# Sharing the construction of the node one-hots for the picked chunks between the Vector and Scalar engines

A Trainium2 kernel in raw Bass, reviewed for correctness before it was run.

## The reference

~~~python
import numpy as np
import jax
import jax.numpy as jnp
def _softmax(x, axis=-1):
    return jax.nn.softmax(x, axis=axis)
def _gelu(x):
    return jax.nn.gelu(x, approximate=True)
def _silu(x):
    return jax.nn.silu(x)
def _sigmoid(x):
    return jax.nn.sigmoid(x)
def _layernorm(x, axis=-1, eps=1e-05):
    m = jnp.mean(x, axis=axis, keepdims=True)
    v = jnp.var(x, axis=axis, keepdims=True)
    return (x - m) / jnp.sqrt(v + eps)
def _scatter_add(tgt, idx, src, axis=0):
    return tgt.at[idx].add(src)
def _segment_sum(src, seg, n):
    return jax.ops.segment_sum(src, seg, n)
kernel_name = 'mk_gnn_resnorm_d1_gnn_r8_aac23d'
def setup_inputs(seed: int=0):
    np.random.seed(seed)
    _w = jnp.asarray
    def _rec_inputs():
        import jax
        import jax.numpy as jnp
        _gk = jax.random.key(seed)
        x = -0.0005121 + 1.001 * jax.random.normal(jax.random.fold_in(_gk, 1), (6250, 64), jnp.float32)
        src = jax.random.randint(jax.random.fold_in(_gk, 2), (200000,), 0, 6250, jnp.int32)
        dst = jax.random.randint(jax.random.fold_in(_gk, 3), (200000,), 0, 6250, jnp.int32)
        _o = jnp.argsort(dst, stable=True)
        src = src[_o]
        dst = dst[_o]
        edge_attr_64 = 0.000135552 + 1.00015 * jax.random.normal(jax.random.fold_in(_gk, 11), (200000, 64), jnp.float32)
        edge_weight = jax.random.uniform(jax.random.fold_in(_gk, 13), (200000,), jnp.float32, 0.0, 0.999998)
        return (x, src, dst, edge_attr_64, edge_weight)
    x, src, dst, edge_attr_64, edge_weight = _rec_inputs()
    def _L0_gnn_setup():
        import jax, jax.numpy as jnp
        import numpy as np
        N = 6250
        E = 100000
        DIN = 64
        DOUT = 64
        K = 5
        def _mixed(x, weights, edge_weights, edge_attr, Wgcn, bgcn, Wsage_s, Wsage_n, bsage, gin_eps, Wgin, bgin, Wgc1, Wgc2, bgc, Wedge, bedge, src, dst):
            n = x.shape[0]
            seg = lambda v: jax.ops.segment_sum(v, dst, num_segments=n)
            xs = x[src]
            deg_w = jnp.maximum(seg(edge_weights), 1.0)
            deg_c = jnp.maximum(seg(jnp.ones_like(edge_weights)), 1.0)
            norm = edge_weights / jnp.sqrt(deg_w[src] * deg_w[dst])
            gcn = seg(norm[:, None] * xs) @ Wgcn + bgcn
            sage = x @ Wsage_s + seg(xs) / deg_c[:, None] @ Wsage_n + bsage
            agg_w = seg(edge_weights[:, None] * xs)
            gin = ((1.0 + gin_eps) * x + agg_w) @ Wgin + bgin
            gconv = x @ Wgc1 + agg_w @ Wgc2 + bgc
            eop = seg(edge_weights[:, None] * jax.nn.relu(xs + edge_attr)) @ Wedge + bedge
            ops = jnp.stack([gcn, sage, gin, gconv, eop])
            return jnp.einsum('k,knd->nd', weights, ops)
        key = jax.random.key(seed)
        ks = jax.random.split(key, 18)
        s = 1.0 / np.sqrt(DIN)
        f32 = jnp.float32
        return {'x': jax.random.normal(ks[0], (N, DIN), f32), 'weights': jax.random.uniform(ks[1], (K,), f32), 'edge_weights': jax.random.uniform(ks[2], (E,), f32), 'edge_attr': jax.random.normal(ks[3], (E, DIN), f32), 'Wgcn': jax.random.normal(ks[4], (DIN, DOUT), f32) * s, 'bgcn': jnp.zeros((DOUT,), f32), 'Wsage_s': jax.random.normal(ks[5], (DIN, DOUT), f32) * s, 'Wsage_n': jax.random.normal(ks[6], (DIN, DOUT), f32) * s, 'bsage': jnp.zeros((DOUT,), f32), 'gin_eps': jnp.zeros((), f32), 'Wgin': jax.random.normal(ks[7], (DIN, DOUT), f32) * s, 'bgin': jnp.zeros((DOUT,), f32), 'Wgc1': jax.random.normal(ks[8], (DIN, DOUT), f32) * s, 'Wgc2': jax.random.normal(ks[9], (DIN, DOUT), f32) * s, 'bgc': jnp.zeros((DOUT,), f32), 'Wedge': jax.random.normal(ks[10], (DIN, DOUT), f32) * s, 'bedge': jnp.zeros((DOUT,), f32), 'edge_index': jax.random.randint(ks[11], (2, E), 0, N), 'with_linear': 0}
    _L0_gnn_all = _L0_gnn_setup()
    _L0_gnn_in = {k: v for k, v in _L0_gnn_all.items() if k in ('weights', 'Wgcn', 'bgcn', 'Wsage_s', 'Wsage_n', 'bsage', 'gin_eps', 'Wgin', 'bgin', 'Wgc1', 'Wgc2', 'bgc', 'Wedge', 'bedge')}
    del _L0_gnn_all
    return {'x': x, 'src': src, 'dst': dst, 'edge_attr_64': edge_attr_64, 'edge_weight': edge_weight, 'L0_gnn_weights': _L0_gnn_in['weights'], 'L0_gnn_Wgcn': _L0_gnn_in['Wgcn'], 'L0_gnn_bgcn': _L0_gnn_in['bgcn'], 'L0_gnn_Wsage_s': _L0_gnn_in['Wsage_s'], 'L0_gnn_Wsage_n': _L0_gnn_in['Wsage_n'], 'L0_gnn_bsage': _L0_gnn_in['bsage'], 'L0_gnn_gin_eps': _L0_gnn_in['gin_eps'], 'L0_gnn_Wgin': _L0_gnn_in['Wgin'], 'L0_gnn_bgin': _L0_gnn_in['bgin'], 'L0_gnn_Wgc1': _L0_gnn_in['Wgc1'], 'L0_gnn_Wgc2': _L0_gnn_in['Wgc2'], 'L0_gnn_bgc': _L0_gnn_in['bgc'], 'L0_gnn_Wedge': _L0_gnn_in['Wedge'], 'L0_gnn_bedge': _L0_gnn_in['bedge']}
def reference(x, src, dst, edge_attr_64, edge_weight, L0_gnn_weights, L0_gnn_Wgcn, L0_gnn_bgcn, L0_gnn_Wsage_s, L0_gnn_Wsage_n, L0_gnn_bsage, L0_gnn_gin_eps, L0_gnn_Wgin, L0_gnn_bgin, L0_gnn_Wgc1, L0_gnn_Wgc2, L0_gnn_bgc, L0_gnn_Wedge, L0_gnn_bedge):
    import jax
    import jax.numpy as jnp
    def _L0_gnn_ref(x, weights, edge_weights, edge_attr, Wgcn, bgcn, Wsage_s, Wsage_n, bsage, gin_eps, Wgin, bgin, Wgc1, Wgc2, bgc, Wedge, bedge, edge_index, with_linear):
        import jax, jax.numpy as jnp
        import numpy as np
        N = 6250
        E = 100000
        DIN = 64
        DOUT = 64
        K = 5
        def _mixed(x, weights, edge_weights, edge_attr, Wgcn, bgcn, Wsage_s, Wsage_n, bsage, gin_eps, Wgin, bgin, Wgc1, Wgc2, bgc, Wedge, bedge, src, dst):
            n = x.shape[0]
            seg = lambda v: jax.ops.segment_sum(v, dst, num_segments=n)
            xs = x[src]
            deg_w = jnp.maximum(seg(edge_weights), 1.0)
            deg_c = jnp.maximum(seg(jnp.ones_like(edge_weights)), 1.0)
            norm = edge_weights / jnp.sqrt(deg_w[src] * deg_w[dst])
            gcn = seg(norm[:, None] * xs) @ Wgcn + bgcn
            sage = x @ Wsage_s + seg(xs) / deg_c[:, None] @ Wsage_n + bsage
            agg_w = seg(edge_weights[:, None] * xs)
            gin = ((1.0 + gin_eps) * x + agg_w) @ Wgin + bgin
            gconv = x @ Wgc1 + agg_w @ Wgc2 + bgc
            eop = seg(edge_weights[:, None] * jax.nn.relu(xs + edge_attr)) @ Wedge + bedge
            ops = jnp.stack([gcn, sage, gin, gconv, eop])
            return jnp.einsum('k,knd->nd', weights, ops)
        src, dst = (edge_index[0], edge_index[1])
        return _mixed(x, weights, edge_weights, edge_attr, Wgcn, bgcn, Wsage_s, Wsage_n, bsage, gin_eps, Wgin, bgin, Wgc1, Wgc2, bgc, Wedge, bedge, src, dst)
    edge_index = jnp.stack([src, dst])
    x = _layernorm(x + _L0_gnn_ref(x, L0_gnn_weights, edge_weight, edge_attr_64, L0_gnn_Wgcn, L0_gnn_bgcn, L0_gnn_Wsage_s, L0_gnn_Wsage_n, L0_gnn_bsage, L0_gnn_gin_eps, L0_gnn_Wgin, L0_gnn_bgin, L0_gnn_Wgc1, L0_gnn_Wgc2, L0_gnn_bgc, L0_gnn_Wedge, L0_gnn_bedge, edge_index, 0), axis=-1)
    return x
_drawn_inputs = setup_inputs
def setup_inputs(seed=0):
    import zlib
    import numpy as np
    out = dict(_drawn_inputs(seed))
    spreads = {'L0_gnn_bgcn': (0.0, 2.0),
     'L0_gnn_bsage': (0.0, 2.0),
     'L0_gnn_bgin': (0.0, 0.396),
     'L0_gnn_bgc': (0.0, 0.627),
     'L0_gnn_bedge': (0.0, 0.8)}
    factors = {'L0_gnn_Wgcn': 64.0, 'L0_gnn_Wsage_s': 8.0, 'L0_gnn_Wsage_n': 45.703}
    for name, (base, spread) in spreads.items():
        noise = np.random.default_rng([zlib.crc32(name.encode()), seed]).standard_normal(out[name].shape)
        drawn = base * np.exp(spread * noise) if base else spread * noise
        out[name] = jnp.asarray(drawn.astype(out[name].dtype))
    for name, factor in factors.items():
        out[name] = (out[name] * factor).astype(out[name].dtype)
    return out
~~~

## The kernel before

This version passed the check below.

Parts that the change does not touch are left out, as marked.

~~~python
from contextlib import ExitStack
import concourse.bass as bass
import numpy as np
from concourse import mybir
F32 = mybir.dt.float32
F32R = mybir.dt.float32r
BF16 = mybir.dt.bfloat16
F16 = mybir.dt.float16
I32 = mybir.dt.int32
U32 = mybir.dt.uint32
ALU = mybir.AluOpType
ACT = mybir.ActivationFunctionType
AX = mybir.AxisListType
P = 128
N, D = 6250, 64
E = 200000
TILES = 8
CHUNK = P * TILES
CHUNKS = -(-E // CHUNK)
LAST_START = E - CHUNK
LAST_OLD = (CHUNKS - 1) * CHUNK - LAST_START
UNROLL = 4
ACCS = 4
LAG = 4
STEPS = CHUNKS // UNROLL
EARLY = 16
PICKED = 32
HEAD = 3
PACED = 5
BASE = EARLY + PICKED
LATE = CHUNKS - BASE
LATE_STEPS = LATE // UNROLL
EARLY_STEPS = -(-EARLY // UNROLL)
WINDOW = 40
WINDOWS = -(-N // WINDOW)
NT = -(-N // P)
NPAD = P * NT
SUMS = NPAD + WINDOW
TROW = D + 4
BLOCK = D + TROW
PART = D + 2
TOP_BITS = -(1 << 12)
BITS = WINDOW.bit_length()
SHIFTED = NT + NT
PAD = 1 << (BITS - 1)
TURNS = 8
TURN = 4
FAR = 1.0e6
EPS = 1e-5
GROUP = 7
NODE_TILES = 4
NODE_GROUPS = -(-NT // NODE_TILES)
SPLIT = 7
SLOTS = 4
HALF = TILES // 2
UNITS = 2 * PICKED
TURN_CHUNKS = 2
TURN_STEPS = TURN_CHUNKS * SLOTS // UNROLL
ROUNDS = PICKED // TURN_CHUNKS
PLAIN = 1
ROUND = 1.5 * 2.0 ** 23
assert CHUNKS == STEPS * UNROLL and EARLY % UNROLL == 0 and SLOTS == HALF and ACCS == UNROLL == LAG and NT >= WINDOW and NT % GROUP == 0 and 2 * PAD > WINDOW
assert EARLY % 2 == 0 and TURN_CHUNKS == 2 and BASE <= P and NPAD // SPLIT < 2048
assert 2 * (EARLY - 1 - PACED) - 1 <= 2 * WINDOW // TURN
assert BASE % UNROLL == 0 and SPLIT * SPLIT == NT and LATE_STEPS == EARLY_STEPS + ROUNDS * TURN_STEPS + PLAIN and TURN_CHUNKS * SLOTS % UNROLL == 0 and TURNS == 2 * TURN and 2 * WINDOW % TURN == 0
def build(nc, x, src, dst, edge_attr, edge_weight, mix, Wgcn, bgcn, Wsage_s, Wsage_n, bsage,
          gin_eps, Wgin, bgin, Wgc1, Wgc2, bgc, Wedge, bedge, out):
    ctx = ExitStack()
    with ctx:
        def sb(name, shape, dt=F32):
            return ctx.enter_context(nc.sbuf_tensor(name, shape, dt))
        def pb(name, shape):
            return ctx.enter_context(nc.psum_tensor(name, shape, F32))
        def sem(name):
            return ctx.enter_context(nc.semaphore(name))
        table = nc.dram_tensor("node_table", [NPAD, TROW], F32, kind="Internal").ap()
        key_rows = nc.dram_tensor("key_rows", [PICKED * CHUNK], F16, kind="Internal").ap()
        degree_rows = nc.dram_tensor("degree_rows", [2, NPAD], F32, kind="Internal").ap()
        LOW, HIGH = P, CHUNKS - P
# ... lines 80 to 88 left out
        FEATS, HOTS = UNROLL * TILES * BLOCK, UNROLL * TILES * 3 * WINDOW
# ... lines 90 to 138 left out
        inv_root = root_part[:, 0:NT]
        inv_count = sb("inv_count", [P, NT])
        table_sb = sums[:, 1, 0:NT * TROW].rearrange("p (t d) -> p t d", d=TROW)
        table_hi, table_lo = (sb(name, [P, NT, PART], F32R) for name in ("table_hi", "table_lo"))
        top = ring[:, FEATS:FEATS + NT * PART].rearrange("p (t d) -> p t d", d=PART)
        assert NT * TROW <= SUMS and NT * PART <= HOTS
        early_at = -(-nc.sbuf_base // 32) * 32
        early_flat = sb("early_x", [P, EARLY * TILES * D])
        early_x = early_flat[:, :].rearrange("p (c j d) -> p c j d", c=EARLY, d=D)
        row_far = early_flat[:, EARLY * TILES * D - CHUNK:EARLY * TILES * D]
        assert EARLY * TILES * D - CHUNK >= HEAD * TILES * D
        ids = sb("ids", [P, SPLIT])
        e_digit, key_flat = (scratch[:, k * PICKED * TILES:(k + 1) * PICKED * TILES] for k in range(2))
        key_bias = sb("key_bias", [P, 3])
        digit_hot = sb("digit_hot", [P, PICKED * TILES, SPLIT], BF16)
        HOT = SPLIT * P
        at_hots = HEAD * TILES * D
        assert at_hots + HALF * HOT <= EARLY * TILES * D
        node_hot = nc.alloc_sbuf_tensor_at("node_hot", [P, HALF, SPLIT, P], F32R, offset=early_at + 4 * at_hots)
        root_src = sb("root_src", [P, TILES])
        low_src = sb("low_src", [P, TILES])
        sizes = (2 * TILES * D, TILES * D, TILES * 3 * WINDOW, CHUNK, TILES * NT)
        ends = np.cumsum(sizes).tolist()
        sizes_g = (2 * HALF * BLOCK, 2 * HALF * D, HALF * 3 * WINDOW, 2 * SPLIT * PART, CHUNK)
        early = sb("early", [P, max(ends[-1], sum(sizes_g), TURNS * CHUNK // 2)])
        feat_e, attr_e, hot_e, high_e, low_e = (early[:, b - n:b] for b, n in zip(ends, sizes))
# ... lines 165 to 170 left out
        attr_g = attr_g.rearrange("p (s j d) -> p s j d", s=2, d=D)
        hot_g = hot_g.rearrange("p (j k n) -> p j k n", j=HALF, k=3)
        key_all = key_all.bitcast(F16)
        keys_of = [key_all[:, k * CHUNK:(k + 1) * CHUNK].rearrange("p (j e) -> p j e", e=P) for k in range(TURN_CHUNKS)]
        picks = picks.rearrange("p (s c b) -> p s c b", s=2, b=SPLIT)[:, :, 0:D + 1]
        kept = early[:, 0:TURNS * CHUNK // 2].bitcast(BF16).rearrange("p (k e) -> p k e", k=TURNS)
# ... lines 177 to 219 left out
        OUT_BANKS = 4
# ... lines 221 to 249 left out
        relu_ready = sem("relu_ready")
        chunk_product = sem("chunk_product")
        early_idx_loaded, early_gathered = sem("early_idx_loaded"), sem("early_gathered")
        src_all_loaded, attr_e_loaded = sem("src_all_loaded"), sem("attr_e_loaded")
        distance_ready, high_ready = sem("distance_ready"), sem("high_ready")
        roots_product, early_chain, early_copied = sem("roots_product"), sem("early_chain"), sem("early_copied")
        early_summed, early_hots_ready = sem("early_summed"), sem("early_hots_ready")
        early_relu_ready, early_product, early_added = sem("early_relu_ready"), sem("early_product"), sem("early_added")
        added = sem("added")
        key_ready, key_stored = sem("key_ready"), sem("key_stored")
        key_loaded = [sem(f"key_loaded{k}") for k in range(TURN_CHUNKS)]
        key_bias_set, key_row_step = sem("key_bias_set"), sem("key_row_step")
        node_hot_made, picked = sem("node_hot_made"), sem("picked")
        pick_taken, pick_summed = sem("pick_taken"), sem("pick_summed")
        attr_g_loaded = [sem(f"attr_g_loaded{half}") for half in range(2)]
        summed_g, relu_g, hots_g_ready = sem("summed_g"), sem("relu_g"), sem("hots_g_ready")
        product_g, added_g = sem("product_g"), sem("added_g")
        weights_mixed = sem("weights_mixed")
        out_product, straightened, scaled_down = sem("out_product"), sem("straightened"), sem("scaled_down")
        centred, squared, var_ready, root_ready = sem("centred"), sem("squared"), sem("var_ready"), sem("root_ready")
        out_ready, stored = sem("out_ready"), sem("stored")
        FLIPS = 3 * 2 * (TILES // 4)
        DST_FLIPS = FLIPS // 3
        GROUPS = NT // GROUP
        SIGNS = 2 * (WINDOW + 1)
        SIGN_TURNS, WEIGHT_TURNS = -(-SIGNS // TURN), 2 * WINDOW // TURN
# ... lines 276 to 301 left out
        ROWS_LOADED = 4 * 16
# ... lines 303 to 309 left out
        X_LOADED = 3 * 16
        @block.sync
        def _(sp):
# ... lines 313 to 317 left out
            for of, to in node_rows(x, table_sb[:, :, 0:D]):
                sp.dma_start(to, of).then_inc(x_loaded, 16)
            sp.wait_ge(key_row_step, 3)
            sp.dma_start(key_rows.rearrange("(c e) -> c e", e=CHUNK), key_row16[EARLY:BASE]).then_inc(key_stored, 16)
# ... lines 322 to 328 left out
            with sp.Fori(0, n_pass) as v:
# ... lines 330 to 349 left out
                with sp.Fori(0, EARLY_STEPS - 1) as i:
                    for u in range(UNROLL):
# ... lines 352 to 354 left out
                        if u == 0:
                            sp.wait_ge(product_g, v * UNITS + 2)
                        load_early(i * UNROLL + u)
                for u in range(UNROLL):
                    c = (EARLY_STEPS - 1) * UNROLL + u
                    if c < EARLY and u % 2 == 0:
                        load_sources(c)
                    if u % 2 == 0:
                        load_attributes(EARLY_STEPS - 1, u // 2)
                    if c < EARLY:
                        load_early(c)
                sp.wait_ge(key_stored, 16)
                def load_keys(c, k, begun):
                    if begun:
                        sp.wait_ge(node_hot_made, (v * PICKED + c - 1) * 4 + 1)
                    sp.dma_start(key_all[:, k * CHUNK:(k + 1) * CHUNK], key_rows[bass.ds(c * CHUNK, CHUNK)].rearrange(
                        "(a e) -> a e", a=1).to_broadcast([P, CHUNK])).then_inc(key_loaded[k], 16)
                def load_unit(c, half):
                    sp.wait_ge(relu_g, (v * PICKED + c) * 2 + half + 1)
                    sp.dma_start(attr_g[:, half].rearrange("p j d -> p (j d)"), edge_attr[bass.ds((c + EARLY) * CHUNK, CHUNK), :].rearrange(
                        "(p j) d -> p (j d)", p=P)[:, half * HALF * D:(half + 1) * HALF * D]).then_inc(attr_g_loaded[half], 16)
                def turn(s, begun=True):
                    for m in range(TURN_CHUNKS * SLOTS):
                        k, r = m // SLOTS, m % SLOTS
                        c = s * TURN_CHUNKS + k
                        if m % 2:
                            load_attributes(EARLY_STEPS + s * TURN_STEPS + m // UNROLL, m % UNROLL // 2)
                        if r == 1:
# ... lines 383 to 389 left out
                turn(0, begun=False)
                with sp.Fori(1, ROUNDS) as s:
                    turn(s)
                load_attributes(LATE_STEPS - 1, 0)
                load_unit(PICKED - 1, 1)
                load_last()
                sp.wait_ge(rows_stored, 16)
                sp.wait_ge(picked, (v + 1) * (UNITS * HALF) + HALF)
                for k in range(2):
                    sp.dma_start(early_flat[k * D:(k + 1) * D, 0:NPAD],
                                 degree_rows[k:k + 1, :].to_broadcast([D, NPAD])).then_inc(rows_spread, 16)
            full, rest = N // NT, N % NT
            cut, n_out = full - full % 16, 0
# ... lines 403 to 413 left out
            sp.wait_ge(stored, 16 * n_out)
        @block.gpsimd
        def _(pool):
            nc.gpsimd.memset(ident[:], 0.0).then_inc(pool_chain, 1)
            nc.gpsimd.memset(row_far[:], 0.0).then_inc(pool_chain, 1)
            nc.gpsimd.memset(ones[:], 1.0).then_inc(consts, 1)
            pool.wait_ge(pool_chain, 2)
            nc.gpsimd.affine_select(out=ident[:], in_=ident[:], compare_op=ALU.not_equal, fill=1.0, base=0,
                                    pattern=[[-1, P]], channel_multiplier=1).then_inc(consts, 1)
            nc.gpsimd.affine_select(out=row_far[:, 0:LAST_OLD], in_=row_far[:, 0:LAST_OLD], compare_op=ALU.not_equal,
                                    fill=FAR, base=-(HIGH - 1), pattern=[[0, LAST_OLD]],
                                    channel_multiplier=1).then_inc(far_ready, 1)
            nc.gpsimd.iota(iota_b[:], [[1, NT]], base=0, channel_multiplier=0,
                           allow_small_or_imprecise_dtypes=True).then_inc(consts, 1)
            nc.gpsimd.iota(ids[:], [[1, SPLIT]], base=0, channel_multiplier=SPLIT,
                           allow_small_or_imprecise_dtypes=True).then_inc(consts, 1)
            for t, step, n in ((slots, 1, WINDOW), (cuts, 1, WINDOW + 1), (row_starts, NT, P + 2)):
                nc.gpsimd.iota(t, [[step, n]], base=0, channel_multiplier=0,
                               allow_small_or_imprecise_dtypes=True).then_inc(consts, 1)
            pool.wait_ge(early_idx_loaded, 16)
            def gather_early(c):
                for j in range(TILES):
                    nc.gpsimd.indirect_dma_start(
                        out=early_x[:, c, j], out_offset=None, in_=x,
                        in_offset=bass.IndirectOffsetOnAxis(ap=early_idx[:, c, j:j + 1], axis=0),
                    ).then_inc(early_gathered, 16)
            for c in range(HEAD):
                gather_early(c)
                if c == 0:
                    nc.gpsimd.iota(root_part[:, NT:NT + 1], [[0, 1]], base=0, channel_multiplier=1,
                                   allow_small_or_imprecise_dtypes=True).then_inc(consts, 1)
                    nc.gpsimd.iota(minus_mid[:], [[0, 1]], base=-(NT // 2), channel_multiplier=-NT,
                                   allow_small_or_imprecise_dtypes=True).then_inc(consts, 1)
                    nc.gpsimd.memset(table_sb[:, :, D:TROW], 0.0).then_inc(pad_x, 1)
                    nc.gpsimd.memset(table_sb[:, N % NT:, 0:D], 0.0).then_inc(pad_x, 1)
            pool.wait_ge(flip_used, FLIPS - DST_FLIPS)
            pool.wait_ge(base_stored, 1)
            n_pass = pool.value_load(passes[0:1, 0:1], min_val=1, max_val=WINDOWS)
            with pool.Fori(0, n_pass) as v:
                pool.wait_ge(product_g, v * UNITS + 2)
                pool.sem_inc(gathers_begun, 1)
                for c in range(HEAD, EARLY):
# ... lines 456 to 471 left out
        def _(act):
# ... lines 473 to 484 left out
            for to in (e_w, e_src):
# ... lines 486 to 489 left out
                for g, n in groups:
                    for half in range(TILES // 4):
                        q += 1
                        act.wait_ge(flipped, q)
                        nc.scalar.copy(flip_place(to, g, n, half), flip_of(q, n)).then_inc(flip_used, 1)
            act.wait_ge(flip_used, FLIPS - DST_FLIPS)
            act.wait_ge(base_stored, 1)
# ... lines 497 to 509 left out
            act.wait_ge(flipped, FLIPS)
            nc.scalar.activation(key_row, key_row, ACT.Identity, bias=key_bias[0:BASE, 0:1], scale=1.0 / SPLIT).then_inc(key_row_step, 1)
            act.wait_ge(key_row_step, 1)
            nc.scalar.activation(key_row, key_row, ACT.Identity, bias=key_bias[0:BASE, 1:2]).then_inc(key_row_step, 1)
            act.wait_ge(key_row_step, 2)
            nc.scalar.activation(key_row16[0:BASE].rearrange("c (j e) -> c e j", e=P), key_row.rearrange("c (e j) -> c e j", j=TILES),
                                 ACT.Identity, bias=key_bias[0:BASE, 2:3]).then_inc(key_row_step, 1)
            act.wait_ge(key_stored, 16)
            act.wait_ge(zero_ready, 1)
# ... lines 519 to 528 left out
            lift_x(0)
            lift_x(1)
            for k in range(NODE_GROUPS):
                tiles = node_tiles(k)
                act.wait_ge(node_product, k + 1)
                nc.scalar.copy(parts_h[:, tiles.start * D:tiles.stop * D], node_ps[k % 2][:, 0:len(tiles) * D]).then_inc(node_taken, 1)
                if k + 2 < NODE_GROUPS:
                    lift_x(k + 2)
            act.sem_inc(relu_ready, UNROLL)
            act.sem_inc(early_relu_ready, 1)
            act.sem_inc(distance_ready, 1)
            act.sem_inc(relu_g, 2)
            act.sem_inc(rows_spread, 1)
            act.wait_ge(consts, 9)
            with act.Fori(0, n_pass) as v:
                act.wait_ge(early_gathered, early_landed(v))
                def late_chunk(i, u):
                    act.wait_ge(summed_in, v * LATE + i * UNROLL + u + 1)
                    nc.scalar.activation(feat[:, u, :, 0:D], attr[:, u], ACT.Relu).then_inc(relu_ready, 1)
                def far_sources(c, pair, k):
                    if k == 0:
                        act.wait_ge(src_all_loaded, (v * (EARLY // 2) + pair + 1) * 16)
                    act.wait_ge(roots_product, v * EARLY + c + 1)
                    nc.scalar.activation(high_e.rearrange("p (j e) -> p e j", j=TILES), src_all[:, k].rearrange("p (e j) -> p e j", j=TILES),
                                         ACT.Square, bias=minus_mid[:]).then_inc(distance_ready, 1)
                def early_step(i, chunks=UNROLL, following=True):
                    for u in range(UNROLL):
                        c = i * UNROLL + u
                        late_chunk(i, u)
                        if u < chunks:
                            act.wait_ge(early_product, v * EARLY + c + 1)
                            nc.scalar.copy(feat_e[:, :, D:2 * D], early_x[:, c]).then_inc(early_copied, 1)
                            if following or u < chunks - 1:
                                far_sources(c + 1, i * 2 + (u + 1) // 2, (u + 1) % 2)
                            act.wait_ge(early_summed, v * EARLY + c + 1)
                            nc.scalar.activation(feat_e[:, :, 0:D], attr_e, ACT.Relu).then_inc(early_relu_ready, 1)
                def relu_unit(n, half):
                    act.wait_ge(summed_g, v * UNITS + n + 1)
                    nc.scalar.activation(feat_g[:, half, :, 0:D], attr_g[:, half], ACT.Relu).then_inc(relu_g, 1)
                def turn(s, begun=True):
                    for m in range(TURN_CHUNKS * SLOTS):
                        c, r = s * TURN_CHUNKS + m // SLOTS, m % SLOTS
                        late_chunk(EARLY_STEPS + s * TURN_STEPS + m // UNROLL, m % UNROLL)
                        if r == 0 and (begun or m):
                            relu_unit(2 * c - 1, 1)
                        if r == 2:
                            relu_unit(2 * c, 0)
                far_sources(0, 0, 0)
                with act.Fori(0, EARLY_STEPS - 1) as i:
                    early_step(i)
                early_step(EARLY_STEPS - 1, following=False)
                turn(0, begun=False)
                with act.Fori(1, ROUNDS) as s:
                    turn(s)
                for i in range(LATE_STEPS - PLAIN, LATE_STEPS):
                    for u in range(UNROLL):
                        late_chunk(i, u)
                        if (i, u) == (LATE_STEPS - PLAIN, 0):
                            relu_unit(UNITS - 1, 1)
            def straighten(g):
                nc.scalar.copy(straight[g], sums_by_tile[0][:, g * GROUP:(g + 1) * GROUP]).then_inc(straightened, 1)
            act.wait_ge(added, n_pass * LATE + ACCS)
            act.wait_ge(added_g, n_pass * UNITS + 1)
            act.wait_ge(early_added, n_pass * EARLY + 1)
            for g in range(OUT_BANKS):
                straighten(g)
            for g in range(GROUPS + 1):
                if g < GROUPS:
                    act.wait_ge(centred, g + 1)
                    nc.scalar.activation(squares[:, g % 2], h[:, g * GROUP:(g + 1) * GROUP], ACT.Square).then_inc(squared, 1)
                if g + OUT_BANKS < GROUPS:
                    straighten(g + OUT_BANKS)
                if g > 0:
                    tiles = slice((g - 1) * GROUP, g * GROUP)
                    act.wait_ge(var_ready, g)
                    nc.scalar.activation(deg_root[:, tiles], var[:, tiles], ACT.Sqrt, bias=eps_ln[:], scale=1.0 / D
                                         ).then_inc(root_ready, 1)
        @block.vector
        def _(dve):
            chain = [0]
            def link(ins):
                chain[0] += 1
                ins.then_inc(dve_chain, 1)
                dve.wait_ge(dve_chain, chain[0])
            dve.sem_inc(added, ACCS)
            dve.sem_inc(early_added, 1)
            dve.sem_inc(added_g, 1)
            dve.sem_inc(pick_taken, 2)
            dve.sem_inc(node_hot_made, 1)
            nc.vector.memset(zero[:], 0.0).then_inc(zero_ready, 1)
            nc.vector.memset(eps_ln[:], EPS)
            nc.vector.memset(key_bias[:, 0:1], -(SPLIT - 1) / (2.0 * SPLIT))
            nc.vector.memset(key_bias[:, 1:2], ROUND)
            nc.vector.memset(key_bias[:, 2:3], -ROUND).then_inc(key_bias_set, 1)
            nc.vector.memset(deg_node, 0.0)
            nc.vector.memset(row_hot, 0.0)
            nc.vector.memset(least[:], 0.0)
            link(nc.vector.memset(most[:], 0.0))
            dve.wait_ge(dst_loaded, ROWS_LOADED)
            for g, n in groups:
                nc.vector.tensor_reduce(out=least[0:n, g:g + 1], in_=raw_dst[0:n, g], axis=AX.X, op=ALU.min)
# ... lines 630 to 636 left out
            nc.vector.tensor_scalar(passes[:], fits[0:1, :], 1.0 - WINDOWS, float(WINDOWS), ALU.mult, ALU.add)
            link(nc.vector.tensor_scalar(base[:], least[:], fits[:, 0:1], None, ALU.mult))
            nc.vector.tensor_scalar(row_dst[:, 0], raw_dst[:, 0], base[:, 0:1], None, ALU.subtract)
            dve.wait_ge(far_ready, 1)
            nc.vector.scalar_tensor_tensor(out=row_dst[0:HIGH, 1], in0=raw_dst[0:HIGH, 1], scalar=base[0:HIGH, 1:2],
# ... lines 642 to 653 left out
            lo, hi = slice(0, D), slice(D, P)
            def scaled(to, of, by):
                return nc.vector.tensor_scalar(to, of, by, None, ALU.mult)
            def plus(to, of, by):
                return nc.vector.scalar_tensor_tensor(out=to, in0=of, scalar=by, in1=to, op0=ALU.mult, op1=ALU.add)
            link(nc.vector.tensor_scalar(gin_scale[:], eps_sb[:], 1.0, mix_sb[:, 2:3], ALU.add, ALU.mult))
# ... lines 660 to 683 left out
            def window(v, count):
# ... lines 685 to 689 left out
                dve.sem_inc(windows_set, 1)
            dve.wait_ge(consts, 7)
            nc.vector.tensor_copy(at_node, base[:])
            link(nc.vector.tensor_scalar(cuts, cuts, -0.5, None, ALU.add))
            dve.wait_ge(w_lifted, 2)
            DEG_LINKS = 6 + 4 * BITS
# ... lines 696 to 780 left out
            with dve.Fori(0, n_pass) as v:
# ... lines 782 to 800 left out
                def weigh_hots(i, u):
# ... lines 802 to 804 left out
                    weigh(hot[:, u], 2, wroot[:, u]).then_inc(hots_ready, 1)
                def early_step(i, begun=True, chunks=UNROLL):
                    firsts = first_windows(dve, BASE - LAG + i * UNROLL, UNROLL)
                    for u in range(UNROLL):
# ... lines 809 to 821 left out
                def pick(n, c, half, tiles):
                    q = v * (UNITS * HALF) + n * HALF
                    for k in tiles:
                        if k == 0:
                            dve.wait_ge(product_g, v * UNITS + n - 1 + 2)
                        dve.wait_ge(picked, q + k + 1 + HALF)
                        hot_c = digit_hot[:, bass.ds(c * TILES + half * HALF + k, 1), :].to_broadcast([P, D + 1, SPLIT])
                        nc.vector.tensor_tensor(out=picks[:, k % 2], in0=pick_ps[k % 2].rearrange("p (b c) -> p c b", b=SPLIT)[:, 0:D + 1],
                                                in1=hot_c, op=ALU.mult).then_inc(pick_taken, 1)
                    for k in tiles:
                        dve.wait_ge(pick_taken, q + k + 1 + 2)
                        last = nc.vector.tensor_reduce(out=feat_g[:, half, k, D:2 * D + 1], in_=picks[:, k % 2], axis=AX.X,
                                                       op=ALU.add)
                        if k == HALF - 1:
                            last.then_inc(pick_summed, 1)
                def hot_nodes(s, k, p):
                    made = v * (2 * UNITS) + (s * TURN_CHUNKS + k) * SLOTS + p
                    to = node_hot[:, 2 * (p % 2):2 * (p % 2) + 2]
                    dve.wait_ge(key_loaded[k], (v * ROUNDS + s + 1) * 16)
                    dve.wait_ge(picked, made * 2 + 2)
                    for a in range(SPLIT):
                        last = nc.vector.tensor_scalar(to[:, :, a], keys_of[k][:, 2 * p:2 * p + 2], ids[:, a:a + 1], None, ALU.is_equal)
                    last.then_inc(node_hot_made, 1)
                def unit_features(n, c, half):
                    it = v * UNITS + n
                    tiles = slice(half * HALF, (half + 1) * HALF)
                    weights = e_w[:, bass.ds(c + EARLY, 1), tiles].rearrange("p c j -> p (c j)")
                    wins = e_win[:, bass.ds(c + EARLY, 1), tiles].rearrange("p c j -> p (c j)")
                    dve.wait_ge(product_g, it + 2)
                    window_hots(hot_g, wins, HALF)
                    dve.wait_ge(pick_summed, it + 1)
                    nc.vector.tensor_copy(w_g, weights)
                    nc.vector.tensor_tensor(out=wroot_g, in0=weights, in1=feat_g[:, half, :, 2 * D], op=ALU.mult)
                    dve.wait_ge(attr_g_loaded[half], (v * PICKED + c + 1) * 16)
                    nc.vector.tensor_tensor(out=attr_g[:, half], in0=attr_g[:, half], in1=feat_g[:, half, :, D:2 * D],
                                            op=ALU.add).then_inc(summed_g, 1)
                    dve.wait_ge(summed_g, it + 1)
                    weigh(hot_g, 1, w_g, HALF)
                    weigh(hot_g, 2, wroot_g, HALF).then_inc(hots_g_ready, 1)
                def add_unit(n, c, late_adds):
                    first, = first_windows(dve, c + EARLY, 1)
                    dve.wait_ge(product_g, v * UNITS + n + 1 + 2)
                    dve.wait_ge(added, v * LATE + late_adds + ACCS)
                    add_sums(acc_g, first, added_g)
                def turn(s, begun=True, following=True):
                    for m in range(TURN_CHUNKS * SLOTS):
                        i, u = EARLY_STEPS + s * TURN_STEPS + m // UNROLL, m % UNROLL
                        c, r = s * TURN_CHUNKS + m // SLOTS, m % SLOTS
# ... lines 870 to 872 left out
                        if r in (1, 3) and (begun or m > SLOTS):
                            dve.wait_ge(added_g, v * UNITS + 2 * c + (r == 3))
                        elif m < 2 and not begun:
                            dve.wait_ge(early_added, v * EARLY + EARLY + m)
                        add(i * UNROLL + u - LAG, u - LAG, firsts[u])
                        weigh_hots(i, u)
                        if m == 0 and not begun:
                            add_early(EARLY - 1, EARLY - LAG + 1)
                            dve.wait_ge(rows_spread, v * 32 + 1)
                            hot_nodes(s, 0, 0)
                        if r:
# ... lines 884 to 909 left out
                def add_sums(acc, first, done):
# ... lines 911 to 915 left out
                    last.then_inc(done, 1)
                def window_hots(to, wins, n=TILES):
                    return nc.vector.tensor_tensor(
                        out=to[:, :, 0], in0=wins.unsqueeze(2).to_broadcast([P, n, WINDOW]),
                        in1=iota_ps[:, 0:WINDOW].unsqueeze(1).to_broadcast([P, n, WINDOW]), op=ALU.is_equal)
                def weigh(to, k, by, n=TILES):
                    return nc.vector.tensor_tensor(out=to[:, :, k], in0=to[:, :, 0],
                                                   in1=by.unsqueeze(2).to_broadcast([P, n, WINDOW]), op=ALU.mult)
# ... lines 924 to 958 left out
                for i in range(LATE_STEPS - PLAIN, LATE_STEPS):
                    firsts = first_windows(dve, BASE - LAG + i * UNROLL, UNROLL)
                    for u in range(UNROLL):
                        slot = (i - LATE_STEPS + PLAIN) * UNROLL + u
                        features(i, u, last=i == LATE_STEPS - 1)
                        if slot in (1, 3):
                            dve.wait_ge(added_g, v * UNITS + UNITS + (slot == 3))
                        add(i * UNROLL + u - LAG, u - LAG, firsts[u])
                        weigh_hots(i, u)
# ... lines 968 to 982 left out
            def combine(g):
                tiles = slice(g * GROUP, (g + 1) * GROUP)
                dve.wait_ge(out_product, g + 1)
                nc.vector.tensor_tensor(out=h[:, tiles], in0=sum_ps[g % OUT_BANKS], in1=h_node[:, tiles],
                                        op=ALU.add).then_inc(centred, 1)
            def scale(g):
                tiles = slice(g * GROUP, (g + 1) * GROUP)
                dve.wait_ge(root_ready, g + 1)
                link(nc.vector.reciprocal(var[:, tiles], deg_root[:, tiles]))
                nc.vector.tensor_tensor(out=h[:, tiles], in0=h[:, tiles], in1=per_node(var, tiles), op=ALU.mult).then_inc(out_ready, 1)
            dve.wait_ge(rows_spread, n_pass * 32 + 1)
            dve.wait_ge(added, n_pass * LATE + ACCS)
            dve.wait_ge(added_g, n_pass * UNITS + 1)
            dve.wait_ge(early_added, n_pass * EARLY + 1)
            dve.wait_ge(node_taken, NODE_GROUPS)
# ... lines 998 to 1012 left out
        def _(pe):
# ... lines 1014 to 1017 left out
            pe.sem_inc(product_g, 2)
            pe.wait_ge(consts, 7)
            pe.wait_ge(unfit_ready, 1)
            nc.tensor.matmul(misc_ps[:, 0:1], ones[:], unfit_any[:], start=True, stop=True).then_inc(unfit_counted, 1)
            pe.wait_ge(base_ready, 1)
            for g, n in groups:
# ... lines 1024 to 1080 left out
            with pe.Fori(0, n_pass) as v:
                def segment_sums(to, features, hots, tiles=TILES):
                    for j in range(tiles):
                        last = nc.tensor.matmul(to[:, 0:3 * WINDOW], features[:, j, 0:2 * D],
                                                hots[:, j].rearrange("p k n -> p (k n)"),
                                                start=(j == 0), stop=(j == tiles - 1))
                    return last
                def late_chunk(i, u):
                    it = v * LATE + i * UNROLL + u
                    pe.wait_ge(relu_ready, it + 1 + UNROLL)
                    pe.wait_ge(hots_ready, it + 1)
                    pe.wait_ge(added, it + 1)
                    segment_sums(acc_ps[u], feat[:, u], hot[:, u]).then_inc(chunk_product, 1)
                def pick_tile(n, k):
                    q = v * (UNITS * HALF) + n * HALF + k
                    pe.wait_ge(table_split, 2)
                    pe.wait_ge(early_added, v * EARLY + EARLY + 1)
                    pe.wait_ge(node_hot_made, v * (2 * UNITS) + n * 2 + k // 2 + 2)
                    pe.wait_ge(pick_taken, q + 1)
                    for a in range(SPLIT):
                        for part in (table_hi, table_lo):
                            last = nc.tensor.matmul(pick_ps[k % 2], node_hot[:, k, a],
                                                    part[:, a * SPLIT:(a + 1) * SPLIT].rearrange("p b c -> p (b c)"),
                                                    start=a == 0 and part is table_hi, stop=a == SPLIT - 1 and part is table_lo)
                    last.then_inc(picked, 1)
                def unit_product(n, half):
                    it = v * UNITS + n
                    pe.wait_ge(relu_g, it + 1 + 2)
                    pe.wait_ge(hots_g_ready, it + 1)
                    pe.wait_ge(added_g, it + 1)
                    segment_sums(acc_g, feat_g[:, half], hot_g, HALF).then_inc(product_g, 1)
                def turn(s, begun=True):
                    for m in range(TURN_CHUNKS * SLOTS):
                        i, u = EARLY_STEPS + s * TURN_STEPS + m // UNROLL, m % UNROLL
                        c, r = s * TURN_CHUNKS + m // SLOTS, m % SLOTS
                        late_chunk(i, u)
                        for pair in range(2):
                            pick_tile(2 * c + r // 2, 2 * (r % 2) + pair)
                        if r == 3:
                            unit_product(2 * c, 0)
                        if r == 1 and (begun or m > SLOTS):
                            unit_product(2 * c - 1, 1)
                def early_step(i, chunks=UNROLL):
                    for u in range(UNROLL):
                        e = v * EARLY + i * UNROLL + u
                        if u < chunks:
                            pe.wait_ge(pick_taken, v * (UNITS * HALF) + 2)
                            pe.wait_ge(high_ready, e + 1)
                            for j in range(TILES):
# ... lines 1130 to 1159 left out
INPUTS = ("x", "src", "dst", "edge_attr_64", "edge_weight", "L0_gnn_weights", "L0_gnn_Wgcn", "L0_gnn_bgcn",
          "L0_gnn_Wsage_s", "L0_gnn_Wsage_n", "L0_gnn_bsage", "L0_gnn_gin_eps", "L0_gnn_Wgin", "L0_gnn_bgin",
          "L0_gnn_Wgc1", "L0_gnn_Wgc2", "L0_gnn_bgc", "L0_gnn_Wedge", "L0_gnn_bedge")
def kernel(**inputs):
# ... lines 1164 to 1167 left out
    for name in INPUTS:
# ... lines 1169 to 1172 left out
        args.append(nc.dram_tensor(f"in_{name}", a.shape, mybir.dt.from_np(a.dtype), kind="ExternalInput").ap())
    out = nc.dram_tensor("out", (N, D), F32, kind="ExternalOutput").ap()
# ... lines 1175 to 1177 left out
~~~

## The change

The one-hot matrices that pick source rows out of the on-chip node table were built entirely on the Vector engine, seven `is_equal` passes per pair of tiles. The change leaves the first four digit groups there and gives the last three to the Scalar engine. That engine squares key minus id, then applies `Relu(1 - 2*d)`, which is 1 at distance zero and 0 at any other integer. Each engine gets its own completion semaphore, and the matrix engine and the key loader wait for both halves.

~~~diff
--- before.py
+++ after.py
@@ -57,8 +57,9 @@
 TURN_CHUNKS = 2
 TURN_STEPS = TURN_CHUNKS * SLOTS // UNROLL
 ROUNDS = PICKED // TURN_CHUNKS
 PLAIN = 1
+LOW_A = 4
 ROUND = 1.5 * 2.0 ** 23
 assert CHUNKS == STEPS * UNROLL and EARLY % UNROLL == 0 and SLOTS == HALF and ACCS == UNROLL == LAG and NT >= WINDOW and NT % GROUP == 0 and 2 * PAD > WINDOW
 assert EARLY % 2 == 0 and TURN_CHUNKS == 2 and BASE <= P and NPAD // SPLIT < 2048
 assert 2 * (EARLY - 1 - PACED) - 1 <= 2 * WINDOW // TURN
@@ -147,8 +148,9 @@
         early_x = early_flat[:, :].rearrange("p (c j d) -> p c j d", c=EARLY, d=D)
         row_far = early_flat[:, EARLY * TILES * D - CHUNK:EARLY * TILES * D]
         assert EARLY * TILES * D - CHUNK >= HEAD * TILES * D
         ids = sb("ids", [P, SPLIT])
+        minus_ids = sb("minus_ids", [P, SPLIT])
         e_digit, key_flat = (scratch[:, k * PICKED * TILES:(k + 1) * PICKED * TILES] for k in range(2))
         key_bias = sb("key_bias", [P, 3])
         digit_hot = sb("digit_hot", [P, PICKED * TILES, SPLIT], BF16)
         HOT = SPLIT * P
@@ -258,9 +260,9 @@
         added = sem("added")
         key_ready, key_stored = sem("key_ready"), sem("key_stored")
         key_loaded = [sem(f"key_loaded{k}") for k in range(TURN_CHUNKS)]
         key_bias_set, key_row_step = sem("key_bias_set"), sem("key_row_step")
-        node_hot_made, picked = sem("node_hot_made"), sem("picked")
+        low_hot_made, node_far, node_hot_made, picked = sem("low_hot_made"), sem("node_far"), sem("node_hot_made"), sem("picked")
         pick_taken, pick_summed = sem("pick_taken"), sem("pick_summed")
         attr_g_loaded = [sem(f"attr_g_loaded{half}") for half in range(2)]
         summed_g, relu_g, hots_g_ready = sem("summed_g"), sem("relu_g"), sem("hots_g_ready")
         product_g, added_g = sem("product_g"), sem("added_g")
@@ -366,8 +368,9 @@
                 sp.wait_ge(key_stored, 16)
                 def load_keys(c, k, begun):
                     if begun:
                         sp.wait_ge(node_hot_made, (v * PICKED + c - 1) * 4 + 1)
+                        sp.wait_ge(low_hot_made, (v * PICKED + c - 1) * 4 + 1)
                     sp.dma_start(key_all[:, k * CHUNK:(k + 1) * CHUNK], key_rows[bass.ds(c * CHUNK, CHUNK)].rearrange(
                         "(a e) -> a e", a=1).to_broadcast([P, CHUNK])).then_inc(key_loaded[k], 16)
                 def load_unit(c, half):
                     sp.wait_ge(relu_g, (v * PICKED + c) * 2 + half + 1)
@@ -423,8 +426,10 @@
             nc.gpsimd.affine_select(out=row_far[:, 0:LAST_OLD], in_=row_far[:, 0:LAST_OLD], compare_op=ALU.not_equal,
                                     fill=FAR, base=-(HIGH - 1), pattern=[[0, LAST_OLD]],
                                     channel_multiplier=1).then_inc(far_ready, 1)
             nc.gpsimd.iota(iota_b[:], [[1, NT]], base=0, channel_multiplier=0,
+                           allow_small_or_imprecise_dtypes=True).then_inc(consts, 1)
+            nc.gpsimd.iota(minus_ids[:], [[-1, SPLIT]], base=0, channel_multiplier=-SPLIT,
                            allow_small_or_imprecise_dtypes=True).then_inc(consts, 1)
             nc.gpsimd.iota(ids[:], [[1, SPLIT]], base=0, channel_multiplier=SPLIT,
                            allow_small_or_imprecise_dtypes=True).then_inc(consts, 1)
             for t, step, n in ((slots, 1, WINDOW), (cuts, 1, WINDOW + 1), (row_starts, NT, P + 2)):
@@ -537,10 +542,11 @@
             act.sem_inc(relu_ready, UNROLL)
             act.sem_inc(early_relu_ready, 1)
             act.sem_inc(distance_ready, 1)
             act.sem_inc(relu_g, 2)
+            act.sem_inc(node_hot_made, 1)
             act.sem_inc(rows_spread, 1)
-            act.wait_ge(consts, 9)
+            act.wait_ge(consts, 10)
             with act.Fori(0, n_pass) as v:
                 act.wait_ge(early_gathered, early_landed(v))
                 def late_chunk(i, u):
                     act.wait_ge(summed_in, v * LATE + i * UNROLL + u + 1)
@@ -564,11 +570,22 @@
                             nc.scalar.activation(feat_e[:, :, 0:D], attr_e, ACT.Relu).then_inc(early_relu_ready, 1)
                 def relu_unit(n, half):
                     act.wait_ge(summed_g, v * UNITS + n + 1)
                     nc.scalar.activation(feat_g[:, half, :, 0:D], attr_g[:, half], ACT.Relu).then_inc(relu_g, 1)
+                def hot_nodes(s, n, k, half, pair):
+                    made = v * (2 * UNITS) + n * 2 + pair
+                    to, tile = node_hot[:, 2 * pair:2 * pair + 2], half * HALF + 2 * pair
+                    act.wait_ge(key_loaded[k], (v * ROUNDS + s + 1) * 16)
+                    act.wait_ge(picked, made * 2 + 2)
+                    for a in range(LOW_A, SPLIT):
+                        last = nc.scalar.activation(to[:, :, a], keys_of[k][:, tile:tile + 2], ACT.Square, bias=minus_ids[:, a:a + 1])
+                    last.then_inc(node_far, 1)
+                    act.wait_ge(node_far, made + 1)
+                    nc.scalar.activation(to[:, :, LOW_A:], to[:, :, LOW_A:].bitcast(F32), ACT.Relu, bias=ones[:, 0:1], scale=-2.0).then_inc(node_hot_made, 1)
                 def turn(s, begun=True):
                     for m in range(TURN_CHUNKS * SLOTS):
                         c, r = s * TURN_CHUNKS + m // SLOTS, m % SLOTS
+                        hot_nodes(s, 2 * c + r // 2, m // SLOTS, r // 2, r % 2)
                         late_chunk(EARLY_STEPS + s * TURN_STEPS + m // UNROLL, m % UNROLL)
                         if r == 0 and (begun or m):
                             relu_unit(2 * c - 1, 1)
                         if r == 2:
@@ -576,8 +593,9 @@
                 far_sources(0, 0, 0)
                 with act.Fori(0, EARLY_STEPS - 1) as i:
                     early_step(i)
                 early_step(EARLY_STEPS - 1, following=False)
+                act.wait_ge(rows_spread, v * 32 + 1)
                 turn(0, begun=False)
                 with act.Fori(1, ROUNDS) as s:
                     turn(s)
                 for i in range(LATE_STEPS - PLAIN, LATE_STEPS):
@@ -613,9 +631,9 @@
             dve.sem_inc(added, ACCS)
             dve.sem_inc(early_added, 1)
             dve.sem_inc(added_g, 1)
             dve.sem_inc(pick_taken, 2)
-            dve.sem_inc(node_hot_made, 1)
+            dve.sem_inc(low_hot_made, 1)
             nc.vector.memset(zero[:], 0.0).then_inc(zero_ready, 1)
             nc.vector.memset(eps_ln[:], EPS)
             nc.vector.memset(key_bias[:, 0:1], -(SPLIT - 1) / (2.0 * SPLIT))
             nc.vector.memset(key_bias[:, 1:2], ROUND)
@@ -838,11 +856,11 @@
                     made = v * (2 * UNITS) + (s * TURN_CHUNKS + k) * SLOTS + p
                     to = node_hot[:, 2 * (p % 2):2 * (p % 2) + 2]
                     dve.wait_ge(key_loaded[k], (v * ROUNDS + s + 1) * 16)
                     dve.wait_ge(picked, made * 2 + 2)
-                    for a in range(SPLIT):
+                    for a in range(LOW_A):
                         last = nc.vector.tensor_scalar(to[:, :, a], keys_of[k][:, 2 * p:2 * p + 2], ids[:, a:a + 1], None, ALU.is_equal)
-                    last.then_inc(node_hot_made, 1)
+                    last.then_inc(low_hot_made, 1)
                 def unit_features(n, c, half):
                     it = v * UNITS + n
                     tiles = slice(half * HALF, (half + 1) * HALF)
                     weights = e_w[:, bass.ds(c + EARLY, 1), tiles].rearrange("p c j -> p (c j)")
@@ -1094,8 +1112,9 @@
                 def pick_tile(n, k):
                     q = v * (UNITS * HALF) + n * HALF + k
                     pe.wait_ge(table_split, 2)
                     pe.wait_ge(early_added, v * EARLY + EARLY + 1)
+                    pe.wait_ge(low_hot_made, v * (2 * UNITS) + n * 2 + k // 2 + 2)
                     pe.wait_ge(node_hot_made, v * (2 * UNITS) + n * 2 + k // 2 + 2)
                     pe.wait_ge(pick_taken, q + 1)
                     for a in range(SPLIT):
                         for part in (table_hi, table_lo):
~~~

## The check

The check is the build for the chip, then a run in the instruction-level simulator with its race detector on. The run must end, and the outputs must be finite and agree with the reference within bounds. The ways it can end:

A. it passes
B. a data race: two accesses to the same memory (SBUF, PSUM or DRAM) that nothing orders, a PSUM bank conflict among them
C. a semaphore race: a wait that different increments can meet, or an increment or clear that is not ordered with a wait and can change what the wait sees
D. deadlock or hang: instructions wait on each other for ever, whether the build finds the cycle, the simulator stops, or the run times out
E. NaN or inf turns up in an output or on the way
F. wrong values: finite, but they differ from the reference by more than the check allows
G. a read of memory that was never written or still holds another tile's data, or an access out of bounds
H. the build refuses the kernel: no space, an operand or instruction that the hardware rules do not allow, or a check of the builder such as low-precision accumulation
I. the chip stops the program with an error

## The review, before the run

**Numerics (safe).** ScalarE computes func(scale·in + bias) (the Trainium skill, "ScalarE: Activation LUTs"). Keys and ids stay below 896, exact in fp16. `minus_ids` is -(7p + a), the negative of `ids`. A zero difference gives 0 and then 1. Any other square is at least 1, so 1 - 2d ≤ -1 and Relu gives 0. Rounding of the F32R intermediate cannot turn a nonzero square into zero.

**Shapes (safe).** `to[:, :, a]` and `keys_of[k][:, tile:tile + 2]` are both [128, 2, 128]. `tile = half*4 + 2*pair` equals the Vector side's `2*p`. The `bitcast(F32)` keeps the element size. The Relu reads only elements that the three Squares wrote, after `act.wait_ge(node_far, made + 1)`.

**node_hot (safe).** VectorE writes a = 0..3 and ScalarE writes a = 4..6, which are disjoint. Made index j = 4c + r brings each semaphore to j + 2 from its initial 1, and `pick_tile` asks for `n*2 + k//2 + 2` = j + 2 on both. Reuse waits for `picked` at 2j + 2. `picked` appears to start at 4, so that means 2j - 2 tiles done, the picks through j - 2.

**Alias with early_x (safe).** node_hot covers floats 1536 to 5120 of `early_flat`. ScalarE has finished its own copies and has waited `early_summed` for chunk 15. The new `rows_spread` wait covers the spread of an earlier pass.

**Keys (safe).** `load_keys` waits for 4(c - 1) + 1 on both semaphores, so both readers of chunk c - 2 are done.

**Deadlock.** ScalarE builds j before `late_chunk` of slot j and needs, besides the key load, only picks j - 2. Those need hots and takes from earlier slots. `relu_unit(2c, 0)` needs picks 4c and 4c + 1, both already supplied. No cycle found. The unseen loader lines leave a little doubt.

**Constants (least trust).** `consts` is a running count on one Pool queue. Before, its increments were:
- ones 1, ident 2, iota_b 3, ids 4
- slots 5, cuts 6, row_starts 7
- root_part 8, minus_mid 9

The new `iota(minus_ids)` sits after iota_b, so every later one moves up:
- minus_ids 4, ids 5, slots 6, cuts 7
- row_starts 8, root_part 9, minus_mid 10

The ScalarE wait was raised from 9 to 10 and covers minus_ids, minus_mid and ones. `dve.wait_ge(consts, 7)` and `pe.wait_ge(consts, 7)` were not raised. Seven used to mean that row_starts was written; it now stops at cuts.

PE visibly needs only ones there, which is still covered. VectorE is different. Its wait stands directly before `tensor_copy(at_node, base[:])` and the degree preparation. row_starts holds 130 values in steps of 49, the boundaries that `row_hot` plausibly needs to place a window base in a row. Needing cuts alone would have asked for 6, so the old 7 points to a row_starts read in the omitted lines that follow.

`far_ready` is signalled before these iotas. `w_lifted` is not visibly tied to Pool's later work. `pad_x` follows row_starts on Pool, but probably reaches VectorE only through the x loads, after the degree work. So the Pool write and the VectorE read of row_starts appear to have no ordering edge. In simulated time the iota almost certainly finishes first, so values should be right. A detector that credits a wait only with the increments needed to reach its threshold will report the pair. If an unseen wait orders them, or the detector credits every increment already landed, the version passes.

**Build.** `minus_ids` takes 28 bytes per partition, and `early_at` is computed before it. Two semaphores are added. Neither looks like a limit, though total SBUF use is not visible.

A 0.35, B 0.49, C 0.03, D 0.05, E 0.01, F 0.02, G 0.01, H 0.03, I 0.01

Forecast: B.

## The result

The version failed with a data race.

~~~text
RaceCondition: Single-core race (core 0)
READ(scratch) without proper synchronization with prior op WRITE(scratch) which is Pool instruction #16, but this READ is only synchronized with Pool instructions through #15.
Prior Instruction I-498 :  PL Iota out=[dt.float32@scratch_set+179:[[1568, 128], [1, 130]]] pattern=[[49, 130]] base=0 channel_multiplier=0  update:S[consts]++1
Current Instruction I-6398 : DVE TensorScalarPtr out=[dt.float32@ring_set+4096:[[8064, 128], [1, 130]]] in=[dt.float32@scratch_set+179:[[1568, 128], [1, 130]], dt.float32@ring_set+4698:[[8064, 128], [1, 1]]] op0=AluOpType.is_le reverse0=False op1=AluOpType.bypass reverse1=False apply_transpose=False is_tensor_scalar_addr=False is_scalar_tensor_tensor=False is_tensor_tensor_scan=False negate_second_output=False 
~~~

## The repair

A later version passed the same check. Against the failing version:

~~~diff
--- before.py
+++ after.py
@@ -422,38 +422,38 @@
             nc.gpsimd.memset(ones[:], 1.0).then_inc(consts, 1)
             pool.wait_ge(pool_chain, 2)
             nc.gpsimd.affine_select(out=ident[:], in_=ident[:], compare_op=ALU.not_equal, fill=1.0, base=0,
                                     pattern=[[-1, P]], channel_multiplier=1).then_inc(consts, 1)
             nc.gpsimd.affine_select(out=row_far[:, 0:LAST_OLD], in_=row_far[:, 0:LAST_OLD], compare_op=ALU.not_equal,
                                     fill=FAR, base=-(HIGH - 1), pattern=[[0, LAST_OLD]],
                                     channel_multiplier=1).then_inc(far_ready, 1)
             nc.gpsimd.iota(iota_b[:], [[1, NT]], base=0, channel_multiplier=0,
                            allow_small_or_imprecise_dtypes=True).then_inc(consts, 1)
-            nc.gpsimd.iota(minus_ids[:], [[-1, SPLIT]], base=0, channel_multiplier=-SPLIT,
-                           allow_small_or_imprecise_dtypes=True).then_inc(consts, 1)
             nc.gpsimd.iota(ids[:], [[1, SPLIT]], base=0, channel_multiplier=SPLIT,
                            allow_small_or_imprecise_dtypes=True).then_inc(consts, 1)
             for t, step, n in ((slots, 1, WINDOW), (cuts, 1, WINDOW + 1), (row_starts, NT, P + 2)):
                 nc.gpsimd.iota(t, [[step, n]], base=0, channel_multiplier=0,
                                allow_small_or_imprecise_dtypes=True).then_inc(consts, 1)
             pool.wait_ge(early_idx_loaded, 16)
             def gather_early(c):
                 for j in range(TILES):
                     nc.gpsimd.indirect_dma_start(
                         out=early_x[:, c, j], out_offset=None, in_=x,
                         in_offset=bass.IndirectOffsetOnAxis(ap=early_idx[:, c, j:j + 1], axis=0),
                     ).then_inc(early_gathered, 16)
             for c in range(HEAD):
                 gather_early(c)
                 if c == 0:
                     nc.gpsimd.iota(root_part[:, NT:NT + 1], [[0, 1]], base=0, channel_multiplier=1,
                                    allow_small_or_imprecise_dtypes=True).then_inc(consts, 1)
                     nc.gpsimd.iota(minus_mid[:], [[0, 1]], base=-(NT // 2), channel_multiplier=-NT,
+                                   allow_small_or_imprecise_dtypes=True).then_inc(consts, 1)
+                    nc.gpsimd.iota(minus_ids[:], [[-1, SPLIT]], base=0, channel_multiplier=-SPLIT,
                                    allow_small_or_imprecise_dtypes=True).then_inc(consts, 1)
                     nc.gpsimd.memset(table_sb[:, :, D:TROW], 0.0).then_inc(pad_x, 1)
                     nc.gpsimd.memset(table_sb[:, N % NT:, 0:D], 0.0).then_inc(pad_x, 1)
             pool.wait_ge(flip_used, FLIPS - DST_FLIPS)
             pool.wait_ge(base_stored, 1)
             n_pass = pool.value_load(passes[0:1, 0:1], min_val=1, max_val=WINDOWS)
             with pool.Fori(0, n_pass) as v:
                 pool.wait_ge(product_g, v * UNITS + 2)
                 pool.sem_inc(gathers_begun, 1)
~~~

## Which parts matter

Each of these was run through the same check:

- only the part of the repair at lines 431 to 432 (from `nc.gpsimd.iota(minus_ids[:], [[-1, SPLIT]], base=0, channel_multiplier`) of the failing version: deadlocked ("DeadlockException: Deadlock detected! / simulate(): machine quiescent with 38 timeline(s) still parked — deadlock: /   core 0 I-1044: parked on SemWait { wait: SyncWait { sync_type: semaphore, id: 155, ant_name: Some("chunk_product"), wait_mode: sem_ge_reg, wait_value: None, wait_reg: Some("Pool_tmp_1041") }, receive_overhead_ns: 8 }")
- only the part of the repair at lines 451 to 451 (from `allow_small_or_imprecise_dtypes=True).then_inc(consts, 1)`) of the failing version: failed with a data race ("RaceCondition: Single-core race (core 0) / WRITE(minus_ids) without proper synchronization with prior op WRITE(minus_ids) which is Pool instruction #12, but this WRITE is only synchronized with Pool instructions through #6. / Prior Instruction I-494 :  PL Iota out=[dt.float32@minus_ids_set:[[7, 128], [1, 7]]] pattern=[[-1, 7]] base=0 channel_multiplier=-7  update:S[consts]++1")

## Why

**The fault.** `consts` is one running count, raised by Pool's constant builders in program order. A wait on it names no buffer. It means only that the first so many increments have come.

Before the change the order was ones 1, ident 2, iota_b 3, ids 4, slots 5, cuts 6, row_starts 7, root_part 8, minus_mid 9. The change put `nc.gpsimd.iota(minus_ids[:], [[-1, SPLIT]], base=0, channel_multiplier=-SPLIT,` directly after iota_b, with its own increment. That made minus_ids 4, ids 5, slots 6, cuts 7 and row_starts 8.

The Scalar engine's wait was raised to `act.wait_ge(consts, 10)`. The Vector engine's `dve.wait_ge(consts, 7)` stayed. Seven had included row_starts and now ends at cuts.

**The message.** The prior instruction is a Pool Iota with pattern `[[49, 130]]`. With NT = 49 and P + 2 = 130, that is the `(row_starts, NT, P + 2)` entry of the loop, placed in `scratch`. The current one is a Vector TensorScalarPtr with `is_le` that reads those 130 values.

The tool calls the write Pool #16 and says the read is synchronized only through #15. One of the part runs gives the minus_ids iota as I-494 and Pool #12. Counting on in code order, ids is #13, slots #14, cuts #15 and row_starts #16, which is I-498. The missing cover is therefore exactly one increment. No other wait on the Vector engine's path, `dve.wait_ge(w_lifted, 2)` included, supplied the edge.

**The repair.** It moves the minus_ids iota behind minus_mid, so minus_ids becomes increment 10. row_starts is 7 again, which `dve.wait_ge(consts, 7)` covers, and the Scalar engine's wait for 10 now ends exactly at minus_ids. The missing order is restored, so this is a cure and does not merely quiet the check.

**The two halves.** Neither passes alone.

- Removal only: nine increments remain in the visible Pool code, all ahead of its pass loop. By that count `act.wait_ge(consts, 10)` is never met; it stands after `act.sem_inc(relu_ready, UNROLL)` and before the Scalar engine's pass loop. `relu_ready` stays at 4, while PE's first `late_chunk` needs 5, so that product never raises `chunk_product`. The reported wait on `chunk_product`, held in a Pool register, fits this. Its own line is among those left out.
- Insertion only: minus_ids is written twice, and the detector reports the second Pool write against the first. By count the row_starts gap would remain, since the first iota still sits ahead of it. That run reported the other race, so it does not show this.

Raising the Vector wait to `dve.wait_ge(consts, 8)` should close the reported pair as well (not run).

**Unrelated lines.** The Scalar `hot_nodes`, `node_far`, `low_hot_made`, the key loader's second wait and the `rows_spread` wait all stay as they were in the version that passes.

**Not settled.** The values the failing version would have produced are not shown. Nor is it shown whether `pe.wait_ge(consts, 7)`, or a `consts` wait in a left-out line, had also lost cover.

## On a chip

It could do harm: the Trainium skill's architecture overview says that engines run in parallel and synchronize only through semaphores, so nothing holds the Vector read back until the row_starts iota has landed, and a stale read would feed wrong values into the `is_le` comparison. In practice the iota follows cuts directly on Pool, while the Vector engine still has a copy, a linked operation and a `w_lifted` wait to pass, so the window looks hard to hit. This rests on the code and that page; no chip run is shown.

## The review in hindsight

The review was right, and about the exact pair. The deciding step was to write out the `consts` count before and after the change and set it against every visible wait: "Seven used to mean that row_starts was written; it now stops at cuts."

The read of row_starts was not in the printed lines. The review inferred it from the old threshold: "Needing cuts alone would have asked for 6". The message confirmed the inference. It also checked `far_ready`, `w_lifted` and `pad_x` as possible substitute edges before judging that none appeared to serve.

Its remark that values should be right is neither confirmed nor refuted by the run, which stopped on the race. No real flaw shows.

## What to carry to other kernels

When an increment is inserted into a running-count semaphore that one engine raises in order, every later producer's number moves up by that amount. List the producers with their new numbers and recheck every wait on that semaphore, on every engine, not only the engine that the change is about. Where that engine raises the count once through, outside a loop, appending the new producer after the last one leaves the old thresholds meaning what they did, and the new consumer's wait has to reach the new number. Move the producer and its increment as one, because a wait whose threshold the increments do not reach hangs.
